# A change to a kernel

A Trainium2 kernel in raw Bass. Each change is traced through the code before it is run; then its result is given, and at the end why.

## The inputs

From the reference program:

~~~python
kernel_name = 'mk_flamingo_gated_d1_seqx_r8_4ef6cb'
~~~

The reference program's inputs, by name, type and shape:

~~~text
x: float32 [32, 128, 128]
ctx_1024: float32 [32, 120, 128]
mask_Bx1x1xS2_ik0: int32 [32, 1, 1, 120]
g_xattn: float32 [1]
g_ffn: float32 [1]
L0_xattn_Wq: float32 [128, 128]
L0_xattn_bq: float32 [128]
L0_xattn_Wk: float32 [128, 128]
L0_xattn_bk: float32 [128]
L0_xattn_Wv: float32 [128, 128]
L0_xattn_bv: float32 [128]
L0_ffn_w_up: float32 [512, 128]
L0_ffn_w_down: float32 [128, 512]
~~~

## The kernel

This version passes the check below. Parts that the changes do not touch are left out, as marked.

~~~python
from contextlib import ExitStack
import concourse.bass as bass
from concourse import mybir
F32 = mybir.dt.float32
F32R = mybir.dt.float32r
BF16 = mybir.dt.bfloat16
I32 = mybir.dt.int32
ALU = mybir.AluOpType
ACT = mybir.ActivationFunctionType
AX = mybir.AxisListType
B, S, D = 32, 128, 128
KV = 120
H, HD = 16, 8
F = 512
NB = 4
QUADS = B // NB
# ... lines 17 to 22 stand in the diff
VC = 32
NT = 3 * G + 1
def flamingo_kernel(nc, x, context, mask, g_xattn, g_ffn, wq, bq, wk, bk, wv, bv, w_up, w_down, out):
    ctx = ExitStack()
    with ctx:
        def sb(name, shape, dt=F32):
            return ctx.enter_context(nc.sbuf_tensor(name, shape, dt))
        def psum(name, shape):
            return ctx.enter_context(nc.psum_tensor(name, shape, F32))
        def sem(name):
            return ctx.enter_context(nc.semaphore(name))
        xs = sb("xs", [S, B + 1, D])
        ident = sb("ident", [128, 128])
        ident_b = sb("ident_b", [128, 128], BF16)
        ones = sb("ones", [128, 128])
        select = {n: sb(n, [128, G, 128], F32R) for n in ("q_hi_sel", "q_lo_sel", "k_hi_sel", "k_lo_sel")}
        w_raw = sb("w_raw", [128, 3, D])
        w_t = sb("w_t", [128, 3, D])
        q_bias = sb("q_bias", [128, 1])
        k_bias = sb("k_bias", [128, 1])
        v_bias = sb("v_bias", [128, D])
        gates = sb("gates", [128, 2])
        tanh_g = sb("tanh_g", [128, 2])
        gated_bias = sb("gated_bias", [128, D])
        mask_rows = sb("mask_rows", [B, KV], I32)
        mask_rows_f = sb("mask_rows_f", [B, KV])
        valid = sb("valid", [KV, B])
        valid_n = sb("valid_n", [KV, B])
        valid_share = sb("valid_share", [KV, B])
        minus_half = sb("minus_half", [128, B + 1])
        half = sb("half", [128, B + 1])
# ... lines 54 to 58 left out
        stats = sb("stats", [S, NB, 6])
# ... lines 60 to 69 left out
        q_rows = [sb(f"q_rows{p}", [128, G, NB * S], F32R) for p in range(2)]
        k_rows = [sb(f"k_rows{p}", [128, G, NB, KV], F32R) for p in range(2)]
        q_slots = [sb(f"q_slots{p}", [128, G, J, NB // 2, S], F32R) for p in range(2)]
        k_slots = [sb(f"k_slots{p}", [128, G, J, NB // 2, KV], F32R) for p in range(2)]
        v_store = [sb(f"v_blocks{p}", [128, NB, H, VC]) for p in range(2)]
        v_blocks = [v[0:KV] for v in v_store]
# ... lines 76 to 79 left out
        inv_den = sb("inv_den", [S, H])
        att = sb("att", [S, D])
        stats2 = sb("stats2", [S, B + 1, 2, 3])
        mean2 = sb("mean2", [S, B + 1])
        mean_gap = sb("mean_gap", [S, B + 1])
        var2 = sb("var2", [S, B + 1])
        root = sb("root", [S, B + 1])
        var2_eps = sb("var2_eps", [S, B + 1])
        root_eps = sb("root_eps", [S, B + 1])
        ffn_den = sb("ffn_den", [S, B + 1])
        ffn_scale = sb("ffn_scale", [S, B + 1])
        wu_raw = sb("wu_raw", [128, FC, D])
        wd_raw = sb("wd_raw", [D, F])
        tern = sb("tern", [128, 2, F])
        tern_neg = sb("tern_neg", [128, 2, F])
        abs_sum = sb("abs_sum", [128, 2])
        thresh = sb("thresh", [128, 2])
        neg_thresh = sb("neg_thresh", [128, 2])
        wu_t = sb("wu_t", [D, F], F32R)
        wd_t = sb("wd_t", [128, FC, D], F32R)
        y = sb("y", [S, NB, D])
# ... lines 101 to 109 stand in the diff
        rms_inv = sb("rms_inv", [S, NB])
        out_scale = sb("out_scale", [S, NB])
        ps_s = [psum(f"ps_s{i}", [128, 512]) for i in range(2)]
        ps_st = [psum(f"ps_st{i}", [128, 512]) for i in range(2)]
        ps_o = psum("ps_o", [128, 512])
        ps_t = psum("ps_t", [128, 512])
# ... lines 116 to 129 stand in the diff
        tanh_ok = sem("tanh_ok")
        gbias_ok = sem("gbias_ok")
        wt_ps = sem("wt_ps")
        wt_ok = sem("wt_ok")
        maskf_ok = sem("maskf_ok")
        maskt_ps = sem("maskt_ps")
        valid_ok = sem("valid_ok")
        count_ps = sem("count_ps")
        count_ok = sem("count_ok")
        share_ok = sem("share_ok")
        stats_ok = sem("stats_ok")
        moments_ok = sem("moments_ok")
# ... lines 142 to 147 left out
        fill_ok = sem("fill_ok")
# ... lines 149 to 169 left out
        exp_ok = sem("exp_ok")
# ... lines 171 to 175 left out
        x2_ok = sem("x2_ok")
        stats2_ok = sem("stats2_ok")
        moments2_ok = sem("moments2_ok")
        gap_ok = sem("gap_ok")
        root_ok = sem("root_ok")
        den2_ok = sem("den2_ok")
        scale2_ok = sem("scale2_ok")
        abs_ok = sem("abs_ok")
        abs_ps = sem("abs_ps")
        thresh_ok = sem("thresh_ok")
        neg_ok = sem("neg_ok")
        tern_ok = sem("tern_ok")
        ternt_ps = sem("ternt_ps")
        ternt_ok = sem("ternt_ok")
        y_ok = sem("y_ok")
# ... lines 191 to 193 left out
        hhi_ok = sem("hhi_ok")
        hlo_ok = sem("hlo_ok")
        ft_ok = sem("ft_ok")
        back_ps = sem("back_ps")
        up_ps = sem("up_ps")
        gelu_ok = sem("gelu_ok")
        sq_ok = sem("sq_ok")
        sqsum_ok = sem("sqsum_ok")
        down_ps = sem("down_ps")
# ... lines 203 to 205 left out
        rmse_ok = sem("rmse_ok")
        rinv_ok = sem("rinv_ok")
        oscale_ok = sem("oscale_ok")
# ... lines 209 to 216 stand in the diff
                for par in range(2):
                    step(it, par, 2)
            step(QUADS // 2 - 1, 0, 1)
            step(QUADS // 2 - 1, 1, 0)
        @block.sync
        def _(sp):
# ... lines 223 to 234 stand in the diff
            def load_mask(q):
# ... lines 236 to 253 stand in the diff
                    sp.dma_start(slots[half][32 * j:32 * j + 32, :, j].rearrange("p g b s -> p g (b s)").bitcast(F32),
# ... lines 255 to 272 stand in the diff
                if ahead == 2:
                    sp.wait_ge(invalid_ok, q + 2)
                    load_mask(q + 2)
                    sp.wait_ge(ct_ps, q + 1)
                    load_context(q + 2, par)
                    load_x(q + 2, par)
                if ahead:
                    spread_quad(q + 1, 1 - par)
            quads(sp, step)
            with sp.Fori(0, QUADS) as q:
                sp.wait_ge(res_ok, RES0 + NB * (q + 1))
                sp.dma_start(out[bass.ds(q * NB, NB)].rearrange("b s d -> s b d"),
                             xs[:, bass.ds(q * NB + 1, NB), :]).then_inc(st_out, 16)
            sp.wait_ge(st_out, 16 * QUADS)
        @block.gpsimd
        def _(pool):
            pool.memset(ident[:], 0.0).then_inc(ident_zero, 1)
# ... lines 290 to 333 stand in the diff
                pool.wait_ge(meansq_ok, q + 1)
                pool.tensor_tensor(rms[:], mean_sq[:], half[:, 0:NB], ALU.pow).then_inc(rms_ok, 1)
                if ahead:
                    low_parts(q + 1, 1 - par)
# ... lines 338 to 344 stand in the diff
                if n < 2:
                    act.activation(w_t[:, n, :], ps_s[n % 2][:, 0:D], ACT.Copy).then_inc(wt_ok, 1)
                else:
                    act.wait_ge(tanh_ok, 1)
                    act.activation(w_t[:, n, :], ps_s[n % 2][:, 0:D], ACT.Copy, scale=tanh_g[:, 0:1]) \
                        .then_inc(wt_ok, 1)
            def evacuate(task, q, par):
                bank = ps_p[task % 2]
                if task == 0:
                    act.wait_ge(xt_ps, q + 1)
                    act.activation(xn_t[:], bank[:], ACT.Copy).then_inc(xt_ok, 1)
                elif task == 1:
                    act.wait_ge(ct_ps, q + 1)
                    act.activation(context_t[:].rearrange("p b k -> p (b k)"), bank[:, 0:NB * KV], ACT.Copy) \
                        .then_inc(ct_ok, 1)
                elif task == 2:
                    act.wait_ge(q_ps, q + 1)
                    act.activation(q_hi[:], bank[:], ACT.Identity, bias=q_bias[:, 0:1]).then_inc(qhi_ok, 1)
                elif task == 3:
                    act.wait_ge(k_ps, q + 1)
                    act.activation(k_hi[:], bank[:, 0:NB * KV], ACT.Identity, bias=k_bias[:, 0:1]) \
                        .then_inc(khi_ok, 1)
                elif task > 8:
                    g = task - 9
                    act.wait_ge(qrows_ps, G * q + g + 1)
                    act.activation(q_rows[par][:, g, :], bank[:], ACT.Copy).then_inc(qrows_ok, 1)
                elif task > 4:
                    g = task - 5
# ... lines 373 to 380 stand in the diff
                q = 2 * k + par
                for b in range(NB):
                    t = NB * q + b
                    for g in range(G):
                        act.wait_ge(st_ps, G * t + g + 1)
                        act.activation(probs[:, g].rearrange("p j s -> p (j s)"), ps_st[g % 2][0:KV, :], ACT.Exp,
                                       scale=SCALE).then_inc(exp_ok, 1)
                        if ahead and b < 3:
                            evacuate(G * b + g, q + 1, 1 - par)
                    if ahead and b == 2:
                        evacuate(NT - 1, q + 1, 1 - par)
                    act.wait_ge(o_ps, t + 1)
# ... lines 393 to 426 stand in the diff
            pe.wait_ge(ident_ok, 1)
            for n in range(3):
                pe.wait_ge(ld_w, 48)
                if n == 2:
                    pe.wait_ge(wt_ok, 1)
                pe.transpose(ps_s[n % 2][:, 0:D], w_raw[:, n, :], ident[:]).then_inc(wt_ps, 1)
# ... lines 433 to 439 stand in the diff
                q = 2 * k + par
                bank = ps_p[task % 2]
                if task == 0:
                    pe.wait_ge(xn_ok, NB * (q + 1))
                    if not first:
                        pe.wait_ge(qrows_ok, G * q)
                    for b in range(NB):
                        mm = pe.transpose(bank[:, b * S:(b + 1) * S], xn[:, b, :], ident[:])
                    mm.then_inc(xt_ps, 1)
                elif task == 1:
                    pe.wait_ge(fill_ok, NB * (q + 1) + 1)
                    pe.wait_ge(ld_ctx[par], 16 * (k + 1))
                    for b in range(NB):
                        mm = pe.matmul(bank[:, b * KV:(b + 1) * KV], context_in[:, par, b, :], fill[:, b, :],
                                       start=True, stop=True)
                    mm.then_inc(ct_ps, 1)
# ... lines 456 to 462 left out
                elif task == 4:
                    pe.wait_ge(qlo_ok, q + 1)
                    for b in range(NB):
                        mm = pe.matmul(bank[0:KV, b * D:(b + 1) * D], context_t[:, b, :], w_t[:, 2, :],
# ... lines 467 to 495 left out
            def shifted(t, b, par, g):
# ... lines 497 to 500 left out
                for j in range(J):
                    mm = pe.matmul(bank[:, j * S:(j + 1) * S],
# ... lines 503 to 505 left out
            def products(t, q, b, par, g):
                pe.wait_ge(exp_ok, EXP0 + G * t + g + 1)
                if g == 0:
                    pe.wait_ge(o_ok, O0 + t)
                    if b == 0:
                        pe.wait_ge(v_ok, (G + 2) * (q + 1))
                half_of = slice(0, S) if g < 3 else slice(S, 2 * S)
                for j in range(J):
                    mm = pe.matmul(ps_o[32 * j:32 * j + 32, half_of], v_blocks[par][:, b, J * g + j, :],
                                   probs[:, g, j, :], start=(g in (0, 3)), stop=(g in (2, 3)))
                if g == 3:
                    mm.then_inc(o_ps, 1)
            def turn_back(t):
                pe.wait_ge(o_ok, O0 + t)
                pe.wait_ge(x2_ok, X20 + t)
                for n in range(2):
                    mm = pe.transpose(ps_t[:, n * S:(n + 1) * S], att_t[:, n, :], ident[:])
# ... lines 523 to 534 stand in the diff
                    t = NB * q + b
                    if b % 2 == 0:
                        pe.wait_ge(qslots_ok[b // 2], 16 * J * (q + 1))
                    for g in range(G):
# ... lines 539 to 541 left out
                        if g == 1:
                            turn_back(t)
                        if b < 3:
                            if b == 1 and g == 0:
                                pe.wait_ge(kslots_ok[1], 16 * J * (q + 1))
                            scores(t + 1, b + 1, par, g)
                        elif ahead:
                            if g == 0:
                                pe.wait_ge(qrows_ok, G * (q + 2))
                                pe.wait_ge(kslots_ok[0], 16 * J * (q + 2))
                            scores(t + 1, 0, 1 - par, g)
                        if ahead and b < 3:
                            prepare(G * b + g, k + par, 1 - par)
# ... lines 555 to 576 stand in the diff
                for c in range(FC):
                    w = wu_t[:, c * 128:(c + 1) * 128]
                    pe.wait_ge(gelu_ok, FC * q + c + 1)
                    pe.matmul(up_banks[c][:], w, y_hi[:], start=True, stop=False)
                    pe.matmul(up_banks[c][:], w, y_lo[:], start=False, stop=True).then_inc(up_ps, 1)
# ... lines 582 to 606 stand in the diff
                q = 2 * k + par
# ... lines 608 to 655 stand in the diff
                    if q_before:
                        dve.wait_ge(xt_ps, q)
                        dve.wait_ge(ct_ps, q)
                    dve.wait_ge(invalid_ok, q + 1)
                    dve.wait_ge(stats_ok, NB * (q + 1))
                    for b in range(2 * piece - 4, 2 * piece - 2):
                        dve.wait_ge(diag_ok, NB * q + b + 1)
                        dve.scalar_tensor_tensor(out=fill[:, b, :], in0=invalid[:, b, :],
                                                 scalar=valid_share[:, bass.ds(q * NB + b, 1)], in1=diag[:, b, :],
                                                 op0=ALU.mult, op1=ALU.add).then_inc(fill_ok, 1)
                elif piece == 4:
                    for b in range(NB):
                        dve.bn_aggr(moments[:, b, :], stats[:, b, :]).then_inc(moments_ok, 1)
                    dve.wait_ge(moments_ok, NB * (q + 1))
                    dve.tensor_scalar(var_eps[:], moments[:, :, 1], LN_EPS, None, ALU.add).then_inc(vareps_ok, 1)
                else:
                    dve.wait_ge(rstd_ok, q + 1)
                    for b in range(2 * piece - 10, 2 * piece - 8):
                        dve.tensor_scalar(xn[:, b, :], xs[:, q * NB + b + 1, :], moments[:, b, 0:1],
                                          rstd[:, b:b + 1], ALU.subtract, ALU.mult).then_inc(xn_ok, 1)
# ... lines 676 to 707 left out
            def finish(t):
                tb = ps_t[:]
                dve.wait_ge(t_ps, t + 1)
                first = tb[:, 0:128].rearrange("p (j c) -> p j c", j=J)
                second = tb[:, 128:256].rearrange("p (j c) -> p j c", j=J)
                dve.reciprocal(inv_den[:, 0:12].rearrange("p (a j) -> p a j", a=3),
                               first[:, :, 24:27].rearrange("p j a -> p a j")).then_inc(den_ok, 1)
                dve.reciprocal(inv_den[:, 12:16], second[:, :, 24]).then_inc(den_ok, 1)
                dve.wait_ge(den_ok, 2 * t + 1)
                dve.tensor_tensor(att[:, 0:96].rearrange("p (a j i) -> p a j i", a=3, j=J),
                                  first[:, :, 0:24].rearrange("p j (a i) -> p a j i", a=3),
                                  inv_den[:, 0:12].rearrange("p (a j o) -> p a j o", a=3, o=1)
                                  .to_broadcast([S, 3, J, HD]), ALU.mult).then_inc(att_ok, 1)
                dve.wait_ge(den_ok, 2 * t + 2)
                dve.tensor_tensor(att[:, 96:128].rearrange("p (j i) -> p j i", j=J), second[:, :, 0:HD],
                                  inv_den[:, 12:16].rearrange("p (j o) -> p j o", o=1).to_broadcast([S, J, HD]),
                                  ALU.mult).then_inc(att_ok, 1)
                dve.wait_ge(att_ok, 2 * t + 2)
# ... lines 726 to 744 stand in the diff
                    t = NB * q + b
                    for g in range(G):
                        if g == 2:
                            dve.wait_ge(x2_ok, X20 + t + 1)
                        if b < 3 or ahead:
# ... lines 750 to 755 stand in the diff
                            evacuate(G * b + g, q + 1, 1 - par)
                        if g == 1:
                            if b == 1:
                                dve.wait_ge(xb_ok, q + 1)
                            finish(t)
            quads(dve, step)
            finish(B)
# ... lines 763 to 823 stand in the diff
            high_parts(0, 0)
            low_part(1)
# ... lines 826 to 833 stand in the diff
                dve.wait_ge(ssq_ps, q + 1)
                dve.tensor_scalar(mean_sq[:], ps_p[1][:, 0:NB], 1.0 / F, None, ALU.mult).then_inc(meansq_ok, 1)
                if ahead:
                    high_parts(q + 1, 1 - par)
                if ahead == 2:
                    low_part(q + 2)
                dve.wait_ge(rms_ok, q + 1)
                dve.tensor_scalar(rms_inv[:], rms[:], RMS_EPS, None, ALU.add).then_inc(rmse_ok, 1)
                dve.wait_ge(rmse_ok, q + 1)
                dve.reciprocal(rms_inv[:], rms_inv[:]).then_inc(rinv_ok, 1)
                dve.wait_ge(rinv_ok, q + 1)
                dve.tensor_scalar(out_scale[:], rms_inv[:], tanh_g[:, 1:2], None, ALU.mult).then_inc(oscale_ok, 1)
                dve.wait_ge(oscale_ok, q + 1)
                dve.wait_ge(back_ps, q + 1)
                for b in range(NB):
                    dve.scalar_tensor_tensor(out=xs[:, q * NB + b + 1, :], in0=ps_t[:, b * D:(b + 1) * D],
                                             scalar=out_scale[:, b:b + 1], in1=xs[:, q * NB + b + 1, :],
# ... lines 851 to 870 left out
~~~

## The check

Each version is built for the chip and then run in the instruction-level simulator with its race detector on. The run must end, and the outputs must be finite and agree with the reference within bounds. A version can fail by a data race, a semaphore race, a deadlock, NaN or inf, wrong values, a read of memory that it has not written, or a refusal by the build. The simulator fills memory that was never written with NaN and refuses most reads of bytes that still belong to an earlier tile.

## Change 1, to the kernel above

~~~diff
--- before.py
+++ after.py
@@ -17,6 +17,7 @@
 G, J = 4, 4
 C = 4
 FC = F // 128
+FS = 3
 LN_EPS = 1e-5
 RMS_EPS = 1e-8
 SCALE = float(HD) ** -0.5
@@ -101,9 +102,11 @@
         y_hi, y_lo = q_hi, q_lo
         act_h = [v[:].rearrange("p b h c -> p (b h c)").rearrange("p (c n) -> p c n", c=FC) for v in v_store]
         squares = p_store[:].rearrange("p g j s -> p g (j s)")
-        h_hi, h_lo = q_rows
+        h_hi = [r[:, 0:FS, :] for r in q_rows]
+        h_lo = [k[:].rearrange("p g j b k -> p (g j b k)")[:, 0:FS * NB * S].rearrange("p (c n) -> p c n", c=FS)
+                for k in k_slots]
         ffn_t = sb("ffn_t", [D, NB * S])
-        square_sum = sb("square_sum", [128, NB * S])
+        square_sum = sb("square_sum", [128, 2, NB * S])
         gelu_warm = sb("gelu_warm", [128, 1])
         mean_sq = sb("mean_sq", [S, NB])
         rms = sb("rms", [S, NB])
@@ -116,14 +119,18 @@
         ps_p = [psum(f"ps_p{i}", [128, 512]) for i in range(2)]
         ld_x = [sem(f"ld_x{p}") for p in range(2)]
         ld_w = sem("ld_w")
-        ld_small = sem("ld_small")
+        ld_masks = sem("ld_masks")
+        ld_gates = sem("ld_gates")
+        ld_bias = sem("ld_bias")
         ld_ctx = [sem(f"ld_ctx{p}") for p in range(2)]
         ld_mask = sem("ld_mask")
         ld_ffn = sem("ld_ffn")
         ident_zero = sem("ident_zero")
         ident_ok = sem("ident_ok")
         ident_b_ok = sem("ident_b_ok")
-        const_ok = sem("const_ok")
+        ones_ok = sem("ones_ok")
+        power_ok = sem("power_ok")
+        vzero_ok = sem("vzero_ok")
         sel_zero = sem("sel_zero")
         sel_ok = sem("sel_ok")
         pad_ok = sem("pad_ok")
@@ -209,8 +216,9 @@
         res_ok = sem("res_ok")
         st_out = sem("st_out")
         EXP0, O0, X20 = 2, 1, 1
-        GELU0, SUM0, DOWN0, FT0, RES0 = FC, 1, FC, 1, 1
+        GELU0, SUM0, FT0, RES0 = FC, 1, 1, 1
         up_banks = ps_s + ps_st
+        EARLY, LATE = slice(0, B + 1 - NB), slice(B + 1 - NB, B + 1)
         block = ctx.enter_context(nc.Block())
         def quads(eng, step):
             with eng.Fori(0, QUADS // 2 - 1) as it:
@@ -223,12 +231,15 @@
             def load_x(q, par):
                 sp.dma_start(xs[:, bass.ds(q * NB + 1, NB), :], x[bass.ds(q * NB, NB)].rearrange("b s d -> s b d")) \
                     .then_inc(ld_x[par], 16)
+            sp.dma_start(mask_rows[:], mask).then_inc(ld_masks, 16)
             load_x(0, 0)
+            for n, w in enumerate((wq, wk, wv)):
+                sp.dma_start(w_raw[:, n, :], w).then_inc(ld_w, 16)
             sp.dma_start(mask_in[:], mask[0:NB].rearrange("b k -> (b k)").rearrange("(o n) -> o n", o=1)
                          .to_broadcast([KV, NB * KV])).then_inc(ld_mask, 16)
-            sp.dma_start(mask_rows[:], mask).then_inc(ld_small, 16)
-            for n, w in enumerate((wq, wk, wv)):
-                sp.dma_start(w_raw[:, n, :], w).then_inc(ld_w, 16)
+            for n, g in enumerate((g_xattn, g_ffn)):
+                sp.dma_start(gates[:, n:n + 1], g.rearrange("(o n) -> o n", o=1).to_broadcast([128, 1])) \
+                    .then_inc(ld_gates, 16)
             def load_context(q, par):
                 sp.dma_start(context_in[:, par], context[bass.ds(q * NB, NB)].rearrange("b k d -> k b d")) \
                     .then_inc(ld_ctx[par], 16)
@@ -236,18 +247,15 @@
                 sp.dma_start(mask_in[:], mask[bass.ds(q * NB, NB)].rearrange("b k -> (b k)")
                              .rearrange("(o n) -> o n", o=1).to_broadcast([KV, NB * KV])).then_inc(ld_mask, 16)
             load_context(0, 0)
-            sp.dma_start(q_bias[:], bq.rearrange("(p o) -> p o", o=1)).then_inc(ld_small, 16)
-            sp.dma_start(k_bias[:], bk.rearrange("(p o) -> p o", o=1)).then_inc(ld_small, 16)
-            sp.dma_start(v_bias[:], bv.rearrange("(o n) -> o n", o=1).to_broadcast([128, D])).then_inc(ld_small, 16)
-            for n, g in enumerate((g_xattn, g_ffn)):
-                sp.dma_start(gates[:, n:n + 1], g.rearrange("(o n) -> o n", o=1).to_broadcast([128, 1])) \
-                    .then_inc(ld_small, 16)
+            sp.dma_start(q_bias[:], bq.rearrange("(p o) -> p o", o=1)).then_inc(ld_bias, 16)
+            sp.dma_start(k_bias[:], bk.rearrange("(p o) -> p o", o=1)).then_inc(ld_bias, 16)
+            sp.dma_start(v_bias[:], bv.rearrange("(o n) -> o n", o=1).to_broadcast([128, D])).then_inc(ld_bias, 16)
+            sp.dma_start(wu_raw[:], w_up.rearrange("(c p) d -> p c d", p=128)).then_inc(ld_ffn, 16)
+            sp.dma_start(wd_raw[:], w_down).then_inc(ld_ffn, 16)
             load_context(1, 1)
             load_x(1, 1)
             sp.wait_ge(invalid_ok, 1)
             load_mask(1)
-            sp.dma_start(wu_raw[:], w_up.rearrange("(c p) d -> p c d", p=128)).then_inc(ld_ffn, 16)
-            sp.dma_start(wd_raw[:], w_down).then_inc(ld_ffn, 16)
             def spread(rows, width, slots, done, half):
                 n = NB // 2 * width
                 for j in range(J):
@@ -255,18 +263,21 @@
                                  rows[32 * j:32 * j + 32, :, half * n:(half + 1) * n].bitcast(F32)) \
                         .then_inc(done[half], 16)
             def spread_quad(q, par, first=False):
+                if first:
+                    sp.wait_ge(pad_ok, 2)
                 k_flat = k_rows[par][:].rearrange("p g b k -> p g (b k)")
                 sp.wait_ge(krows_ok, G * (q + 1))
                 spread(k_flat, KV, k_slots, kslots_ok, 0)
                 sp.wait_ge(qrows_ok, G * (q + 1))
                 spread(q_rows[par], S, q_slots, qslots_ok, 0)
-                if not first:
+                if first:
+                    sp.wait_ge(pad_ok, 4)
+                else:
                     sp.wait_ge(s_ps, G * NB * q)
                 spread(k_flat, KV, k_slots, kslots_ok, 1)
                 if not first:
                     sp.wait_ge(st_ps, G * NB * q)
                 spread(q_rows[par], S, q_slots, qslots_ok, 1)
-            sp.wait_ge(pad_ok, 4)
             spread_quad(0, 0, first=True)
             def step(k, par, ahead):
                 q = 2 * k + par
@@ -290,44 +301,54 @@
             pool.wait_ge(ident_zero, 1)
             pool.affine_select(out=ident[:], in_=ident[:], compare_op=ALU.not_equal, fill=1.0, base=0,
                                pattern=[[-1, 128]], channel_multiplier=1).then_inc(ident_ok, 1)
-            pool.memset(minus_half[:], -0.5).then_inc(const_ok, 1)
-            pool.memset(half[:], 0.5).then_inc(const_ok, 1)
-            pool.memset(ones[:], 1.0).then_inc(const_ok, 1)
-            pool.memset(v_blocks[0], 0.0).then_inc(const_ok, 1)
-            for n in range(2):
-                pool.memset(k_slots[n][:].bitcast(F32), 0.0).then_inc(pad_ok, 1)
-            def ahead_of(q):
+            pool.memset(ones[:], 1.0).then_inc(ones_ok, 1)
+            pool.memset(minus_half[:], -0.5).then_inc(power_ok, 1)
+            pool.memset(half[:], 0.5).then_inc(power_ok, 1)
+            def diagonals(q):
                 pool.wait_ge(fill_ok, NB * q + 1)
                 for b in range(NB):
                     pool.tensor_tensor(diag[:, b, :], ident[0:KV, 0:KV],
                                        valid[:, bass.ds(q * NB + b, 1)].to_broadcast([KV, KV]), ALU.mult) \
                         .then_inc(diag_ok, 1)
+            def deviations(q):
                 pool.wait_ge(vareps_ok, q + 1)
                 pool.tensor_tensor(rstd[:], var_eps[:], minus_half[:, 0:NB], ALU.pow).then_inc(rstd_ok, 1)
+            def add_bias(q):
                 pool.wait_ge(xn_ok, NB * (q + 1))
                 pool.tensor_tensor(xs[:, bass.ds(q * NB + 1, NB), :], xs[:, bass.ds(q * NB + 1, NB), :],
                                    gated_bias[:].rearrange("p (o n) -> p o n", o=1).to_broadcast([S, NB, D]),
                                    ALU.add).then_inc(xb_ok, 1)
+            pool.wait_ge(power_ok, 2)
+            deviations(0)
+            pool.wait_ge(valid_ok, 1)
+            diagonals(0)
+            pool.memset(k_slots[0][:].bitcast(F32), 0.0).then_inc(pad_ok, 1)
+            diagonals(1)
+            pool.memset(q_slots[0][:].bitcast(F32), 0.0).then_inc(pad_ok, 1)
+            deviations(1)
+            pool.memset(k_slots[1][:].bitcast(F32), 0.0).then_inc(pad_ok, 1)
+            pool.memset(q_slots[1][:].bitcast(F32), 0.0).then_inc(pad_ok, 1)
             pool.wait_ge(gbias_ok, 1)
-            pool.wait_ge(valid_ok, 1)
-            pool.memset(v_blocks[1], 0.0).then_inc(const_ok, 1)
-            ahead_of(0)
-            for n in range(2):
-                pool.memset(q_slots[n][:].bitcast(F32), 0.0).then_inc(pad_ok, 1)
-            ahead_of(1)
+            add_bias(0)
+            add_bias(1)
             def step(k, par, ahead):
                 if ahead == 2:
-                    ahead_of(2 * k + par + 2)
+                    q = 2 * k + par + 2
+                    diagonals(q)
+                    deviations(q)
+                    add_bias(q)
             quads(pool, step)
-            pool.wait_ge(moments2_ok, 4)
-            pool.tensor_tensor(root[:], var2[:], half[:], ALU.pow).then_inc(root_ok, 1)
-            pool.wait_ge(moments2_ok, 5)
-            pool.tensor_tensor(root_eps[:], var2_eps[:], half[:], ALU.pow).then_inc(root_ok, 1)
+            for n, cols in enumerate((EARLY, LATE)):
+                pool.wait_ge(moments2_ok, 5 * n + 4)
+                pool.tensor_tensor(root[:, cols], var2[:, cols], half[:, cols], ALU.pow).then_inc(root_ok, 1)
+                pool.wait_ge(moments2_ok, 5 * n + 5)
+                pool.tensor_tensor(root_eps[:, cols], var2_eps[:, cols], half[:, cols], ALU.pow) \
+                    .then_inc(root_ok, 1)
             def low_parts(q, par):
-                for c in range(FC):
-                    pool.wait_ge(hhi_ok, FC * q + c + 1)
-                    pool.tensor_tensor(h_lo[:, c, :], act_h[par][:, c, :], h_hi[:, c, :].bitcast(F32), ALU.subtract) \
-                        .then_inc(hlo_ok, 1)
+                for c in range(FS):
+                    pool.wait_ge(hhi_ok, FS * q + c + 1)
+                    pool.tensor_tensor(h_lo[par][:, c, :], act_h[par][:, c, :], h_hi[par][:, c, :].bitcast(F32),
+                                       ALU.subtract).then_inc(hlo_ok, 1)
             low_parts(0, 0)
             def stage(k, par, ahead):
                 q = 2 * k + par
@@ -338,7 +359,7 @@
             quads(pool, stage)
         @block.scalar
         def _(act):
-            act.wait_ge(ld_small, 16 * 6)
+            act.wait_ge(ld_gates, 32)
             act.activation(tanh_g[:], gates[:], ACT.Tanh).then_inc(tanh_ok, 1)
             for n in range(3):
                 act.wait_ge(wt_ps, n + 1)
@@ -373,8 +394,12 @@
                     act.wait_ge(krows_ps, G * q + g + 1)
                     act.activation(k_rows[par][:, g].rearrange("p b k -> p (b k)"), bank[:, 0:NB * KV], ACT.Copy) \
                         .then_inc(krows_ok, 1)
+            act.wait_ge(ld_bias, 48)
             for task in range(NT):
                 evacuate(task, 0, 0)
+            for n, dst in enumerate((wu_t[:], wd_t[:].rearrange("p c d -> p (c d)"))):
+                act.wait_ge(ternt_ps, n + 1)
+                act.activation(dst, ps_st[n][:], ACT.Copy).then_inc(ternt_ok, 1)
             act.activation(att_t[:], ident[:, 0:1].to_broadcast([128, 2 * S]).rearrange("p (a b) -> p a b", a=2),
                            ACT.Identity, bias=1.0, scale=0.0).then_inc(o_ok, O0)
             def step(k, par, ahead):
@@ -393,34 +418,33 @@
                     act.activation(att_t[:].rearrange("p a s -> p (a s)"), ps_o[:, 0:2 * S], ACT.Copy) \
                         .then_inc(o_ok, 1)
             quads(act, step)
-            act.activation(gelu_warm[:], tanh_g[:, 0:1], ACT.Gelu)
-            for c in range(2 * FC):
-                act.wait_ge(ternt_ps, c + 1)
-                dst = wu_t[:, c * 128:(c + 1) * 128] if c < FC else wd_t[:, c - FC, :]
-                act.activation(dst, ps_s[c % 2][:, 0:128], ACT.Copy).then_inc(ternt_ok, 1)
             def high_part(q):
                 act.wait_ge(yt_ps, q + 1)
                 act.activation(y_hi[:], ps_p[0][:], ACT.Copy).then_inc(yhi_ok, 1)
+            high_part(0)
+            act.activation(gelu_warm[:], tanh_g[:, 0:1], ACT.Gelu)
             def gelus(q, par):
                 for c in range(FC):
                     act.wait_ge(up_ps, FC * q + c + 1)
                     act.activation(act_h[par][:, c, :], up_banks[c][:], ACT.Gelu).then_inc(gelu_ok, 1)
+            def square(q, par):
+                act.wait_ge(sqsum_ok, SUM0 + q)
                 for c in range(FC):
                     act.wait_ge(gelu_ok, GELU0 + FC * q + c + 1)
-                    if c == 0:
-                        act.wait_ge(sqsum_ok, SUM0 + q)
                     act.activation(squares[:, c, :], act_h[par][:, c, :], ACT.Square).then_inc(sq_ok, 1)
-            high_part(0)
             gelus(0, 0)
             high_part(1)
+            square(0, 0)
             def stage(k, par, ahead):
                 q = 2 * k + par
                 if ahead:
                     gelus(q + 1, 1 - par)
+                act.wait_ge(down_ps, q + 1)
+                act.activation(ffn_t[:], ps_o[:], ACT.Copy).then_inc(ft_ok, 1)
                 if ahead == 2:
                     high_part(q + 2)
-                act.wait_ge(down_ps, DOWN0 + FC * (q + 1))
-                act.activation(ffn_t[:], ps_o[:], ACT.Copy).then_inc(ft_ok, 1)
+                if ahead:
+                    square(q + 1, 1 - par)
             quads(act, stage)
         @block.tensor
         def _(pe):
@@ -433,7 +457,7 @@
             pe.wait_ge(maskf_ok, 1)
             pe.transpose(ps_o[0:KV, 0:B], mask_rows_f[:], ident[0:B, 0:B]).then_inc(maskt_ps, 1)
             pe.wait_ge(valid_ok, 1)
-            pe.wait_ge(const_ok, 3)
+            pe.wait_ge(ones_ok, 1)
             pe.matmul(ps_t[0:KV, 0:B], ones[0:KV, 0:KV], valid[:], start=True, stop=True).then_inc(count_ps, 1)
             pe.wait_ge(wt_ok, 3)
             def prepare(task, k, par, first=False):
@@ -523,12 +547,20 @@
                 mm.then_inc(t_ps, 1)
             for task in range(NT):
                 prepare(task, 0, 0, first=True)
+            pe.wait_ge(abs_ok, 2)
+            pe.matmul(ps_o[:, 0:2], ones[:], abs_sum[:], start=True, stop=True).then_inc(abs_ps, 1)
+            pe.wait_ge(tern_ok, 2)
+            for n in range(2):
+                for c in range(FC):
+                    mm = pe.transpose(ps_st[n][:, c * 128:(c + 1) * 128], tern[:, n, c * 128:(c + 1) * 128], ident[:])
+                mm.then_inc(ternt_ps, 1)
             pe.wait_ge(qrows_ok, G)
             pe.wait_ge(kslots_ok[0], 16 * J)
             for g in range(G):
                 scores(0, 0, 0, g, first=True)
             pe.wait_ge(ident_b_ok, 1)
             pe.wait_ge(share_ok, 1)
+            pe.wait_ge(ternt_ok, 2)
             def step(k, par, ahead):
                 q = 2 * k + par
                 for b in range(NB):
@@ -555,22 +587,14 @@
                     if ahead and b == 2:
                         prepare(NT - 1, k + par, 1 - par)
                     products(t, q, b, par, 3)
-            quads(pe, step)
-            turn_back(B)
-            pe.wait_ge(abs_ok, 2)
-            pe.matmul(ps_o[:, 0:2], ones[:], abs_sum[:], start=True, stop=True).then_inc(abs_ps, 1)
-            for c in range(2 * FC):
-                if c == 0:
-                    pe.wait_ge(tern_ok, 2)
-                if c >= 2:
-                    pe.wait_ge(ternt_ok, c - 1)
-                pe.transpose(ps_s[c % 2][:, 0:128], tern[:, c // FC, (c % FC) * 128:(c % FC + 1) * 128], ident[:]) \
-                    .then_inc(ternt_ps, 1)
             def turn_y(q):
                 pe.wait_ge(y_ok, NB * (q + 1))
                 for b in range(NB):
                     mm = pe.transpose(ps_p[0][:, b * S:(b + 1) * S], y[:, b, :], ident[:])
                 mm.then_inc(yt_ps, 1)
+            quads(pe, step)
+            turn_y(0)
+            turn_back(B)
             def up(q):
                 pe.wait_ge(yhi_ok, q + 1)
                 pe.wait_ge(ylo_ok, q + 1)
@@ -582,25 +606,27 @@
             def sum_squares(q):
                 pe.wait_ge(sqsum_ok, SUM0 + q + 1)
                 for b in range(NB):
-                    mm = pe.matmul(ps_p[1][:, b:b + 1], square_sum[:, b * S:(b + 1) * S], ones[:, 0:1],
-                                   start=True, stop=True)
+                    for n in range(2):
+                        mm = pe.matmul(ps_p[1][:, b:b + 1], square_sum[:, n, b * S:(b + 1) * S], ones[:, 0:1],
+                                       start=(n == 0), stop=(n == 1))
                 mm.then_inc(ssq_ps, 1)
-            def down(q):
+            def down(q, par):
                 pe.wait_ge(ft_ok, FT0 + q)
-                for c in range(FC):
-                    pe.wait_ge(hhi_ok, FC * q + c + 1)
-                    pe.matmul(ps_o[:], wd_t[:, c, :], h_hi[:, c, :], start=(c == 0), stop=False)
-                    pe.wait_ge(hlo_ok, FC * q + c + 1)
-                    pe.matmul(ps_o[:], wd_t[:, c, :], h_lo[:, c, :], start=False, stop=(c == FC - 1)) \
-                        .then_inc(down_ps, 1)
+                for c in range(FS, FC):
+                    pe.wait_ge(gelu_ok, GELU0 + FC * q + c + 1)
+                    pe.matmul(ps_o[:], wd_t[:, c, :].bitcast(F32), act_h[par][:, c, :], start=(c == FS), stop=False)
+                for c in range(FS):
+                    pe.wait_ge(hhi_ok, FS * q + c + 1)
+                    pe.matmul(ps_o[:], wd_t[:, c, :], h_hi[par][:, c, :], start=False, stop=False)
+                    pe.wait_ge(hlo_ok, FS * q + c + 1)
+                    mm = pe.matmul(ps_o[:], wd_t[:, c, :], h_lo[par][:, c, :], start=False, stop=(c == FS - 1))
+                mm.then_inc(down_ps, 1)
             def turn_out(q):
                 pe.wait_ge(ft_ok, FT0 + q + 1)
                 pe.wait_ge(res_ok, RES0 + NB * q)
                 for b in range(NB):
                     mm = pe.transpose(ps_t[:, b * D:(b + 1) * D], ffn_t[:, b * S:(b + 1) * S], ident[:])
                 mm.then_inc(back_ps, 1)
-            pe.wait_ge(ternt_ok, 2 * FC)
-            turn_y(0)
             up(0)
             turn_y(1)
             def stage(k, par, ahead):
@@ -608,48 +634,23 @@
                 if ahead:
                     up(q + 1)
                 sum_squares(q)
+                down(q, par)
                 if ahead == 2:
                     turn_y(q + 2)
-                down(q)
                 turn_out(q)
             quads(pe, stage)
         @block.vector
         def _(dve):
-            dve.wait_ge(ld_small, 16 * 6)
+            dve.wait_ge(ld_masks, 16)
             dve.tensor_copy(mask_rows_f[:], mask_rows[:]).then_inc(maskf_ok, 1)
-            for n in select:
-                dve.memset(select[n][:].bitcast(F32), 0.0).then_inc(sel_zero, 1)
-            dve.wait_ge(sel_zero, 4)
-            dve.wait_ge(ident_ok, 1)
-            dve.tensor_copy(ident_b[:], ident[:]).then_inc(ident_b_ok, 1)
-            parts = {"q_hi_sel": (0, 1), "q_lo_sel": (2, 3), "k_hi_sel": (0, 2), "k_lo_sel": (1, 3)}
-            for n, cs in parts.items():
-                for c in cs:
-                    last = dve.tensor_copy(
-                        select[n][:].rearrange("p g (j c i) -> p g j c i", j=J, c=C)[:, :, :, c, :],
-                        ident[:].rearrange("p (g j i) -> p g j i", g=G, j=J))
-            last.then_inc(sel_ok, 1)
-            dve.wait_ge(tanh_ok, 1)
-            dve.tensor_scalar(gated_bias[:], v_bias[:], tanh_g[:, 0:1], None, ALU.mult).then_inc(gbias_ok, 1)
-            dve.wait_ge(maskt_ps, 1)
-            dve.tensor_scalar(valid[:], ps_o[0:KV, 0:B], 0.0, None, ALU.not_equal).then_inc(valid_ok, 1)
-            dve.wait_ge(count_ps, 1)
-            dve.tensor_scalar(valid_n[:], ps_t[0:KV, 0:B], 1.0, None, ALU.max).then_inc(count_ok, 1)
-            dve.wait_ge(count_ok, 1)
-            dve.reciprocal(valid_share[:], valid_n[:]).then_inc(count_ok, 1)
-            dve.wait_ge(count_ok, 2)
-            dve.wait_ge(valid_ok, 1)
-            dve.tensor_tensor(valid_share[:], valid_share[:], valid[:], ALU.mult).then_inc(share_ok, 1)
-            dve.wait_ge(share_ok, 1)
-            dve.memset(var2[:], 0.0).then_inc(fill_ok, 1)
             def ahead_of(k, par, piece, q_before=True):
                 q = 2 * k + par
                 if piece == 0:
-                    dve.wait_ge(ld_x[par], 16 * (k + 1))
                     dve.wait_ge(ld_mask, 16 * (q + 1))
                     dve.tensor_scalar(invalid[:].rearrange("p b k -> p (b k)"), mask_in[:], 0.0, None, ALU.is_equal) \
                         .then_inc(invalid_ok, 1)
                 elif piece == 1:
+                    dve.wait_ge(ld_x[par], 16 * (k + 1))
                     for b in range(NB):
                         dve.bn_stats(stats[:, b, :], xs[:, q * NB + b + 1, :]).then_inc(stats_ok, 1)
                 elif piece in (2, 3):
@@ -726,19 +727,97 @@
                 dve.tensor_tensor(xs[:, t, :], xs[:, t, :], att[:], ALU.add).then_inc(x2_ok, 1)
             def measure(t):
                 dve.bn_stats(stats2[:, t], xs[:, t, :]).then_inc(stats2_ok, 1)
-            for piece in range(7):
-                ahead_of(0, 0, piece, q_before=False)
+            ahead_of(0, 0, 1)
+            ahead_of(0, 0, 4)
+            dve.wait_ge(maskt_ps, 1)
+            dve.tensor_scalar(valid[:], ps_o[0:KV, 0:B], 0.0, None, ALU.not_equal).then_inc(valid_ok, 1)
+            dve.memset(var2[:], 0.0).then_inc(fill_ok, 1)
+            ahead_of(0, 0, 5)
+            ahead_of(0, 0, 6)
+            dve.wait_ge(count_ps, 1)
+            dve.tensor_scalar(valid_n[:], ps_t[0:KV, 0:B], 1.0, None, ALU.max).then_inc(count_ok, 1)
+            dve.wait_ge(count_ok, 1)
+            dve.reciprocal(valid_share[:], valid_n[:]).then_inc(count_ok, 1)
+            dve.wait_ge(count_ok, 2)
+            dve.wait_ge(valid_ok, 1)
+            dve.tensor_tensor(valid_share[:], valid_share[:], valid[:], ALU.mult).then_inc(share_ok, 1)
+            ahead_of(0, 0, 0)
+            dve.wait_ge(share_ok, 1)
+            ahead_of(0, 0, 2, q_before=False)
+            ahead_of(0, 0, 3, q_before=False)
+            for n in select:
+                dve.memset(select[n][:].bitcast(F32), 0.0).then_inc(sel_zero, 1)
+            dve.wait_ge(sel_zero, 4)
+            dve.wait_ge(ident_ok, 1)
+            parts = {"q_hi_sel": (0, 1), "q_lo_sel": (2, 3), "k_hi_sel": (0, 2), "k_lo_sel": (1, 3)}
+            for n, cs in parts.items():
+                for c in cs:
+                    last = dve.tensor_copy(
+                        select[n][:].rearrange("p g (j c i) -> p g j c i", j=J, c=C)[:, :, :, c, :],
+                        ident[:].rearrange("p (g j i) -> p g j i", g=G, j=J))
+            last.then_inc(sel_ok, 1)
             evacuate(2, 0, 0)
+            dve.memset(v_blocks[0], 0.0).then_inc(vzero_ok, 1)
             evacuate(3, 0, 0)
-            dve.wait_ge(const_ok, 5)
+            dve.wait_ge(vzero_ok, 1)
             evacuate(4, 0, 0)
+            dve.wait_ge(tanh_ok, 1)
+            dve.wait_ge(ld_bias, 48)
+            dve.tensor_scalar(gated_bias[:], v_bias[:], tanh_g[:, 0:1], None, ALU.mult).then_inc(gbias_ok, 1)
+            dve.tensor_copy(ident_b[:], ident[:]).then_inc(ident_b_ok, 1)
+            for piece in range(5):
+                ahead_of(0, 1, piece)
+            dve.wait_ge(ld_ffn, 32)
+            raws = [wu_raw[:].rearrange("p c d -> p (c d)"), wd_raw[:]]
+            for n in range(2):
+                dve.tensor_reduce(abs_sum[:, n:n + 1], raws[n], AX.X, ALU.add, apply_absolute_value=True) \
+                    .then_inc(abs_ok, 1)
+            ahead_of(0, 1, 5)
+            ahead_of(0, 1, 6)
+            dve.wait_ge(abs_ps, 1)
+            dve.tensor_scalar(thresh[:], ps_o[:, 0:2], 1.0 / (F * D), 0.5, ALU.mult, ALU.mult).then_inc(thresh_ok, 1)
+            dve.tensor_scalar(neg_thresh[:], ps_o[:, 0:2], 1.0 / (F * D), -0.5, ALU.mult, ALU.mult) \
+                .then_inc(thresh_ok, 1)
+            dve.wait_ge(thresh_ok, 2)
+            for n in range(2):
+                dve.tensor_scalar(tern_neg[:, n, :], raws[n], neg_thresh[:, n:n + 1], None, ALU.is_lt).then_inc(neg_ok, 1)
+            for n in range(2):
+                dve.wait_ge(neg_ok, n + 1)
+                dve.scalar_tensor_tensor(out=tern[:, n, :], in0=raws[n], scalar=thresh[:, n:n + 1],
+                                         in1=tern_neg[:, n, :], op0=ALU.is_gt, op1=ALU.subtract) \
+                    .then_inc(tern_ok, 1)
+            dve.memset(v_blocks[1], 0.0).then_inc(vzero_ok, 1)
+            dve.memset(xs[:, 0, :], 0.0).then_inc(x2_ok, X20)
+            dve.memset(inv_den[:], 0.0).then_inc(exp_ok, EXP0)
             for g in range(G):
                 maximum(0, 0, g)
-            dve.memset(xs[:, 0, :], 0.0).then_inc(x2_ok, X20)
-            dve.memset(inv_den[:], 0.0).then_inc(exp_ok, EXP0)
-            for piece in range(7):
-                ahead_of(0, 1, piece)
+            dve.wait_ge(vzero_ok, 2)
             dve.wait_ge(x2_ok, X20)
+            def moments_of(n, cols):
+                even, odd = stats2[:, cols, 0], stats2[:, cols, 1]
+                dve.tensor_tensor(mean2[:, cols], even[:, :, 1], odd[:, :, 1], ALU.add).then_inc(moments2_ok, 1)
+                dve.tensor_tensor(mean_gap[:, cols], even[:, :, 1], odd[:, :, 1], ALU.subtract).then_inc(moments2_ok, 1)
+                dve.tensor_tensor(var2[:, cols], even[:, :, 2], odd[:, :, 2], ALU.add).then_inc(moments2_ok, 1)
+                dve.wait_ge(moments2_ok, 5 * n + 3)
+                dve.tensor_scalar(mean2[:, cols], mean2[:, cols], 0.5, None, ALU.mult).then_inc(gap_ok, 1)
+                dve.scalar_tensor_tensor(out=mean_gap[:, cols], in0=mean_gap[:, cols], scalar=0.25,
+                                         in1=mean_gap[:, cols], op0=ALU.mult, op1=ALU.mult).then_inc(gap_ok, 1)
+                dve.wait_ge(gap_ok, 2 * n + 2)
+                dve.scalar_tensor_tensor(out=var2[:, cols], in0=var2[:, cols], scalar=1.0 / D, in1=mean_gap[:, cols],
+                                         op0=ALU.mult, op1=ALU.add).then_inc(moments2_ok, 1)
+                dve.wait_ge(moments2_ok, 5 * n + 4)
+                dve.tensor_scalar(var2_eps[:, cols], var2[:, cols], LN_EPS, None, ALU.add).then_inc(moments2_ok, 1)
+            def scales_of(n, cols):
+                dve.wait_ge(root_ok, 2 * n + 2)
+                dve.scalar_tensor_tensor(out=ffn_den[:, cols], in0=root_eps[:, cols], scalar=RMS_EPS,
+                                         in1=root[:, cols], op0=ALU.mult, op1=ALU.add).then_inc(den2_ok, 1)
+                dve.wait_ge(den2_ok, n + 1)
+                dve.reciprocal(ffn_scale[:, cols], ffn_den[:, cols]).then_inc(scale2_ok, 1)
+            def norm(q):
+                for b in range(NB):
+                    dve.tensor_scalar(y[:, b, :], xs[:, q * NB + b + 1, :],
+                                      mean2[:, bass.ds(q * NB + b + 1, 1)], ffn_scale[:, bass.ds(q * NB + b + 1, 1)],
+                                      ALU.subtract, ALU.mult).then_inc(y_ok, 1)
             def step(k, par, ahead):
                 q = 2 * k + par
                 for b in range(NB):
@@ -750,6 +829,14 @@
                             maximum(t + 1, b + 1, g)
                         if g == 2:
                             measure(t)
+                        if ahead == 0 and (b, g) == (1, 0):
+                            dve.wait_ge(stats2_ok, B + 1 - NB)
+                            moments_of(0, EARLY)
+                        if ahead == 0 and (b, g) == (2, 0):
+                            scales_of(0, EARLY)
+                        if ahead == 0 and (b, g) == (2, 3):
+                            dve.wait_ge(scale2_ok, 1)
+                            norm(0)
                         if ahead == 2 and (b, g) in piece_at:
                             ahead_of(k + 1, par, piece_at[b, g])
                         if ahead and b < 3:
@@ -763,61 +850,20 @@
             dve.wait_ge(x2_ok, X20 + B + 1)
             measure(B)
             dve.wait_ge(stats2_ok, B + 1)
-            even, odd = stats2[:, :, 0], stats2[:, :, 1]
-            dve.tensor_tensor(mean2[:], even[:, :, 1], odd[:, :, 1], ALU.add).then_inc(moments2_ok, 1)
-            dve.tensor_tensor(mean_gap[:], even[:, :, 1], odd[:, :, 1], ALU.subtract).then_inc(moments2_ok, 1)
-            dve.tensor_tensor(var2[:], even[:, :, 2], odd[:, :, 2], ALU.add).then_inc(moments2_ok, 1)
-            dve.wait_ge(moments2_ok, 3)
-            dve.tensor_scalar(mean2[:], mean2[:], 0.5, None, ALU.mult).then_inc(gap_ok, 1)
-            dve.scalar_tensor_tensor(out=mean_gap[:], in0=mean_gap[:], scalar=0.25, in1=mean_gap[:],
-                                     op0=ALU.mult, op1=ALU.mult).then_inc(gap_ok, 1)
-            dve.wait_ge(gap_ok, 2)
-            dve.scalar_tensor_tensor(out=var2[:], in0=var2[:], scalar=1.0 / D, in1=mean_gap[:],
-                                     op0=ALU.mult, op1=ALU.add).then_inc(moments2_ok, 1)
-            dve.wait_ge(moments2_ok, 4)
-            dve.tensor_scalar(var2_eps[:], var2[:], LN_EPS, None, ALU.add).then_inc(moments2_ok, 1)
-            dve.wait_ge(ld_ffn, 32)
-            raws = [wu_raw[:].rearrange("p c d -> p (c d)"), wd_raw[:]]
-            for n in range(2):
-                dve.tensor_reduce(abs_sum[:, n:n + 1], raws[n], AX.X, ALU.add, apply_absolute_value=True) \
-                    .then_inc(abs_ok, 1)
-            dve.wait_ge(abs_ps, 1)
-            dve.tensor_scalar(thresh[:], ps_o[:, 0:2], 1.0 / (F * D), 0.5, ALU.mult, ALU.mult).then_inc(thresh_ok, 1)
-            dve.tensor_scalar(neg_thresh[:], ps_o[:, 0:2], 1.0 / (F * D), -0.5, ALU.mult, ALU.mult) \
-                .then_inc(thresh_ok, 1)
-            dve.wait_ge(thresh_ok, 2)
-            for n in range(2):
-                dve.tensor_scalar(tern_neg[:, n, :], raws[n], neg_thresh[:, n:n + 1], None, ALU.is_lt).then_inc(neg_ok, 1)
-            for n in range(2):
-                dve.wait_ge(neg_ok, n + 1)
-                dve.scalar_tensor_tensor(out=tern[:, n, :], in0=raws[n], scalar=thresh[:, n:n + 1],
-                                         in1=tern_neg[:, n, :], op0=ALU.is_gt, op1=ALU.subtract) \
-                    .then_inc(tern_ok, 1)
-            dve.wait_ge(root_ok, 2)
-            dve.scalar_tensor_tensor(out=ffn_den[:], in0=root_eps[:], scalar=RMS_EPS, in1=root[:],
-                                     op0=ALU.mult, op1=ALU.add).then_inc(den2_ok, 1)
-            dve.wait_ge(den2_ok, 1)
-            dve.reciprocal(ffn_scale[:], ffn_den[:]).then_inc(scale2_ok, 1)
-            dve.wait_ge(scale2_ok, 1)
+            moments_of(1, LATE)
+            scales_of(1, LATE)
+            dve.wait_ge(scale2_ok, 2)
             dve.memset(square_sum[:], 0.0).then_inc(sqsum_ok, SUM0)
             dve.memset(rms_inv[:], 0.0).then_inc(res_ok, RES0)
             dve.memset(out_scale[:], 0.0).then_inc(gelu_ok, GELU0)
-            dve.memset(mean_gap[:], 0.0).then_inc(down_ps, DOWN0)
             dve.memset(ffn_den[:], 0.0).then_inc(ft_ok, FT0)
-            def norm(q):
-                for b in range(NB):
-                    dve.tensor_scalar(y[:, b, :], xs[:, q * NB + b + 1, :],
-                                      mean2[:, bass.ds(q * NB + b + 1, 1)], ffn_scale[:, bass.ds(q * NB + b + 1, 1)],
-                                      ALU.subtract, ALU.mult).then_inc(y_ok, 1)
             def low_part(q):
                 dve.wait_ge(yhi_ok, q + 1)
                 dve.tensor_tensor(y_lo[:], ps_p[0][:], y_hi[:].bitcast(F32), ALU.subtract).then_inc(ylo_ok, 1)
             def high_parts(q, par):
-                for c in range(FC):
+                for c in range(FS):
                     dve.wait_ge(gelu_ok, GELU0 + FC * q + c + 1)
-                    dve.wait_ge(down_ps, FC * q + c + 1)
-                    dve.tensor_copy(h_hi[:, c, :], act_h[par][:, c, :]).then_inc(hhi_ok, 1)
-            norm(0)
+                    dve.tensor_copy(h_hi[par][:, c, :], act_h[par][:, c, :]).then_inc(hhi_ok, 1)
             low_part(0)
             dve.wait_ge(yt_ps, 1)
             norm(1)
@@ -826,8 +872,7 @@
             def stage(k, par, ahead):
                 q = 2 * k + par
                 dve.wait_ge(sq_ok, FC * (q + 1))
-                dve.tensor_reduce(square_sum[:], squares.rearrange("p c n -> p n c"), AX.X, ALU.add) \
-                    .then_inc(sqsum_ok, 1)
+                dve.tensor_tensor(square_sum[:], squares[:, 0:2, :], squares[:, 2:4, :], ALU.add).then_inc(sqsum_ok, 1)
                 if ahead == 2:
                     dve.wait_ge(yt_ps, q + 2)
                     norm(q + 2)
~~~

### Trace

1. The diff in order, without judgement.
 - `FS = 3`. `h_hi`/`h_lo` become per-parity views of `q_rows` and `k_slots`. `square_sum` becomes [128, 2, 512].
 - `ld_small` splits into `ld_masks`, `ld_gates`, `ld_bias`. `const_ok` splits into `ones_ok`, `power_ok`, `vzero_ok`. `DOWN0` goes, and `EARLY`/`LATE` columns appear.
 - SP: load order changes, and the `pad_ok` waits move into `spread_quad`.
 - Pool: `ahead_of` splits into `diagonals`, `deviations`, `add_bias`. The root computation runs in two halves, and `low_parts` covers 3 chunks.
 - ACT: waits on the new load semaphores, evacuates ternary transposes from `ps_st` early, and moves squares into `square`.
 - PE: abs sum and ternary transposes move to the prologue. `down` takes chunk 3 in F32 from `act_h`.
 - DVE: the prologue is rewritten, with pieces called in the order 1, 4, 5, 6, 0, 2, 3 for quad 0. Moments come in two halves, `norm(0)` runs inside the last step, and `square_sum` comes from one `tensor_tensor`.

2. SP loads and `pad_ok`. Does a spread write slots before they are zeroed? Pool's order is `k_slots[0]`, `q_slots[0]`, `k_slots[1]`, `q_slots[1]`. Count 2 means both parity-0 buffers are zeroed, and `spread_quad(0, 0, first=True)` touches only those. Count 4 comes before the second halves, so the parity-1 buffers are zeroed before `spread_quad(1, 1)`. This closes by the Pool order and these waits. The old wait on 6 small loads becomes 16, 32 and 48 for 1, 2 and 3 DMAs, each count being the full total of its own semaphore.

3. Pool prologue against DVE. `deviations(0)` needs `power_ok` 2 and `vareps_ok` 1. DVE gives the latter in `ahead_of(0, 0, 4)`, which depends only on `ld_x[0]`. `diagonals(0)` needs `valid_ok` 1 and `fill_ok` 1, and the memset of `var2` supplies the latter. `diagonals(1)` needs `fill_ok` 5 = 1 + 4 from pieces 2 and 3 of quad 0. DVE waits for `diag_ok` 1 to 4 there, which `diagonals(0)` gives. No cycle appears. Pool reads `ident` after `valid_ok`, which follows the mask transpose, itself behind PE's `ident_ok` wait.

4. DVE's first two calls deserve their own trace.
 `ahead_of(0, 0, 1)` runs `dve.wait_ge(ld_x[par], 16 * (k + 1))`, then four times `dve.bn_stats(stats[:, b, :], xs[:, q * NB + b + 1, :]).then_inc(stats_ok, 1)`. These write `stats[:, 0..3]` and take `stats_ok` to 4.
 The next call is `ahead_of(0, 0, 4)`, whose body begins `for b in range(NB): dve.bn_aggr(moments[:, b, :], stats[:, b, :]).then_inc(moments_ok, 1)`. Its only waits are on `moments_ok`, after the aggregations.
 Does anything make the aggregations wait for the statistics? The one wait on those counts is `dve.wait_ge(stats_ok, NB * (q + 1))`, inside pieces 2 and 3. In the old order 0, 1, 2, 3, 4 it ran before piece 4. In the new order pieces 2 and 3 of quad 0 run after pieces 4, 5, 6 and 0. Between `bn_stats` for b = 3 and `bn_aggr` for b = 0 there is no instruction at all.

5. Is one engine's queue order enough for that read? The Trainium skill, in its VectorE page, says the pipeline drain does not make a same-engine read-after-write safe: without a semaphore a following op can see stale data. The wait, or an intervening op, removed it in the measured pair. Here `bn_aggr` b = 0 reads what was written four ops back, and b = 3 reads what was written four ops back as well. On silicon that distance might save the values, but no semaphore orders either pair. The kernel's own shape points the same way: `stats_ok`, `moments_ok`, `count_ok`, `den_ok` and `gap_ok` are all waited on by the engine that increments them. A detector asking for an ordering edge finds none between `bn_stats` and `bn_aggr` of quad 0. The suspicion does not close.

6. Quad 1 for comparison: `for piece in range(5): ahead_of(0, 1, piece)` runs piece 2, with `stats_ok` 8, before piece 4. That call is ordered, so the hole is confined to quad 0.

7. Pieces 5 and 6 of quad 0 read `moments` and `rstd`. They wait for `rstd_ok` 1, which follows `vareps_ok` 1, issued after `moments_ok` 4. Ordered. Piece 2 reads `valid_share` after `share_ok` 1 and `invalid` after `invalid_ok` 1.

8. PE's early ternary work. The abs matmul writes `ps_o` after the last prepare task, and the old `valid` read of `ps_o` preceded `valid_ok`, which PE awaited. The transposes write `ps_st[0]` and `ps_st[1]`, one 2 KiB bank each, ACT copies them, and PE waits for `ternt_ok` 2 before the steps that use `ps_st`. DVE awaits `abs_ps` after its evacuations of tasks 2 to 4 and after `abs_ok` 2, and ACT has no dependence on `tern` before its 12 evacuations. No deadlock.

9. FFN reuse. `high_parts(q + 1)` writes `h_hi[1 - par]`, last read by `down(q - 1)`. It follows `ssq_ps` q + 1, which PE issues after `down(q - 1)`. `gelus(q + 1)` writes `act_h[1 - par]` after `up(q + 1)`, also behind `down(q - 1)`. `square(q + 1)` waits for `sqsum_ok` q + 2, given once `squares` of q have been summed. The view `0:FS * NB * S` is 1536 elements, inside the 1920 of `k_slots`. The unsplit chunk uses F32 on both operands.

10. Two-part moments. In the last step at (1, 0) `stats2_ok` 29 covers columns 0 to 28, since t = 28 was measured at b = 0, g = 2. `norm(0)` reads columns 1 to 4 after `scale2_ok` 1. The counts 5n + 4, 2n + 2 and n + 1 match their increments.

11. Weighing: the `bn_stats` to `bn_aggr` read for quad 0 is unordered on every schedule, and it sits at the very start of the vector queue, before any other new access. The rest traced clean as far as printed. The forecast is a data race reported on `stats`.

Verdict before the run: it fails with a data race (chance of passing: 9 in 100).

### Result

The version failed with a data race.

~~~text
RaceCondition: Single-core race (core 0)
READ(stats) without proper synchronization with prior op WRITE(stats) which is DVE instruction #2, but this READ is only synchronized with DVE instructions through #0.
Prior Instruction I-2692 : DVE BNStats wait:S[ld_x0]>=16 out=[dt.float32@stats_set:[[24, 128], [1, 6]]] in=[dt.float32@xs_set+128:[[4224, 128], [1, 128]]]  update:S[stats_ok]++1
Current Instruction I-2696 : DVE BNStatsAggregate out=[dt.float32@moments_set:[[8, 128], [1, 2]]] in=[dt.float32@stats_set:[[24, 128], [1, 6]]]  update:S[moments_ok]++1
~~~

## Trying a fix

Step 4 found this fault. In the message, I-2692 is a `bn_stats` write raising `stats_ok`, and I-2696 is the wait-free `bn_aggr` read of `stats`, synchronized with DVE only through #0, while the prior write is #2. Piece 4 has to wait for `stats_ok` itself.

~~~diff
--- before.py
+++ after.py
@@ -666,4 +666,5 @@
                                                  op0=ALU.mult, op1=ALU.add).then_inc(fill_ok, 1)
                 elif piece == 4:
+                    dve.wait_ge(stats_ok, NB * (q + 1))
                     for b in range(NB):
                         dve.bn_aggr(moments[:, b, :], stats[:, b, :]).then_inc(moments_ok, 1)
~~~

For quad 0 the wait asks for 4, which piece 1 has already queued, so it orders all four writes before the aggregations and cannot deadlock. Later quads had this count from pieces 2 and 3. The remaining risk is a second fault that the early stop hid, in the reused `q_rows` and `k_slots`, the early ternary work or the split moments. Their printed waits and counts agree, but some lines are left out. Chance of passing: 77 in 100.

The patched version passed the check.

The run confirms that the added wait closes the race and that no second fault shows; the patched version was not run on a chip. It cures the fault, keeps the change, and makes quad 1 repeat a wait already met. A wait between the two direct calls for quad 0 would be narrower. "Later quads had this count from pieces 2 and 3" is printed for quad 1 only; beyond it, the line rests on the left-out `piece_at`.

## Why change 1 failed

Program order on the vector engine does not count as synchronization: the message shows it, and the Trainium skill's VectorE page says that AWS's compiler treats a same-engine read-after-write as needing a semaphore. The old loop `for piece in range(7)` ran the wait of pieces 2 and 3 first. Harm on a chip is unclear: three vector instructions lie between each pair, and this distance was not run on a chip.

The trace in hindsight. The forecast was right. Steps 4 and 5 decided it: the first found the missing wait, and the second rightly refused queue order as closure.

Step 2 misreads the index of the slot buffers. `spread` writes `slots[half]`, so the index is the half of the quad and not its parity, and `spread_quad(0, 0, first=True)` touches all four buffers. The waits still fit: `pad_ok` 2 covers `k_slots[0]` and `q_slots[0]` before the first halves, and `pad_ok` 4 covers `k_slots[1]` and `q_slots[1]` before the second halves of quad 0.

Step 3 says that piece 4 of quad 0 depends only on `ld_x[0]`. The vector queue also waits for `ld_masks` before it, which makes no cycle.

Step 9 is false in one number: "inside the 1920 of `k_slots`". The shape `[128, G, J, NB // 2, KV]` gives 4 × 4 × 2 × 120 = 3840 elements per partition. The value 1920 belongs to `k_rows`, and the 1536-element view fits either way.

Step 8 relies partly on vector evacuation and score lines that are left out. The patched version, which adds one wait line in piece 4, shows that the checker found nothing further there or in the later reuse of step 9. The trace named no second fault.

To carry over. When pieces of a helper are called in a new order, list which piece holds each semaphore wait and check that every piece now running earlier is still ordered after its producer by that wait, by another chain of waits or by an explicit drain, including producers on the same vector engine.
